# Rotary embedding of Q and K computed straight from the projection's PSUM bank on the Vector engine, without the ScalarE evacuation and the half-swap DMA

A Trainium2 kernel in raw Bass, reviewed for correctness before it was run.

## The reference

~~~python
import numpy as np
import jax
import jax.numpy as jnp
def _softmax(x, axis=-1):
    return jax.nn.softmax(x, axis=axis)
def _gelu(x):
    return jax.nn.gelu(x, approximate=True)
def _silu(x):
    return jax.nn.silu(x)
def _sigmoid(x):
    return jax.nn.sigmoid(x)
def _layernorm(x, axis=-1, eps=1e-05):
    m = jnp.mean(x, axis=axis, keepdims=True)
    v = jnp.var(x, axis=axis, keepdims=True)
    return (x - m) / jnp.sqrt(v + eps)
def _scatter_add(tgt, idx, src, axis=0):
    return tgt.at[idx].add(src)
def _segment_sum(src, seg, n):
    return jax.ops.segment_sum(src, seg, n)
kernel_name = 'mk_seq_preln_d1_jaxref_r8_d65210'
def setup_inputs(seed: int=0):
    np.random.seed(seed)
    _w = jnp.asarray
    def _L0_attn_setup():
        import jax, jax.numpy as jnp
        import numpy as np
        N_HEADS, D_MODEL, D_HEAD, SEQ, BATCH = (16, 256, 128, 256, 1)
        ATTN_SCALE = float(np.sqrt(D_HEAD))
        ROPE_BASE = 10000.0
        def _rope_cos_sin(seq_len, d_head, dtype):
            inv_freq = 1.0 / ROPE_BASE ** (jnp.arange(0, d_head, 2, dtype=jnp.float32) / d_head)
            t = jnp.arange(seq_len, dtype=jnp.float32)
            freqs = t[:, None] * inv_freq[None, :]
            return (jnp.cos(freqs).astype(dtype), jnp.sin(freqs).astype(dtype))
        def _apply_rotary(x, cos, sin):
            B, S, H, D = x.shape
            x2 = x.reshape(B, S, H, D // 2, 2)
            xr, xi = (x2[..., 0], x2[..., 1])
            c = cos[None, :, None, :]
            s = sin[None, :, None, :]
            outr = xr * c - xi * s
            outi = xr * s + xi * c
            return jnp.stack([outr, outi], axis=-1).reshape(B, S, H, D)
        key = jax.random.key(seed)
        ks = jax.random.split(key, 9)
        std = 0.02
        return {'resid_pre': jax.random.normal(ks[0], (BATCH, SEQ, D_MODEL), dtype=jnp.float32), 'W_Q': jax.random.normal(ks[1], (N_HEADS, D_MODEL, D_HEAD), dtype=jnp.float32) * std, 'W_K': jax.random.normal(ks[2], (N_HEADS, D_MODEL, D_HEAD), dtype=jnp.float32) * std, 'W_V': jax.random.normal(ks[3], (N_HEADS, D_MODEL, D_HEAD), dtype=jnp.float32) * std, 'W_O': jax.random.normal(ks[4], (N_HEADS, D_HEAD, D_MODEL), dtype=jnp.float32) * std, 'b_Q': jnp.zeros((N_HEADS, D_HEAD), dtype=jnp.float32), 'b_K': jnp.zeros((N_HEADS, D_HEAD), dtype=jnp.float32), 'b_V': jnp.zeros((N_HEADS, D_HEAD), dtype=jnp.float32), 'b_O': jnp.zeros((D_MODEL,), dtype=jnp.float32)}
    _L0_attn_in = _L0_attn_setup()
    def _L0_ffn_setup():
        import jax, jax.numpy as jnp
        import numpy as np
        DIM = 256
        HID = 704
        ZERO_POINT = 128.0
        def _qlinear(x, wq, scale):
            W = (wq.astype(jnp.float32) - ZERO_POINT) * scale[:, None]
            return jnp.einsum('bsd,hd->bsh', x, W)
        key = jax.random.key(seed)
        ks = jax.random.split(key, 7)
        B, S = (4, 256)
        sg = jax.random.uniform(ks[1], (HID,)) * (0.02 / np.sqrt(DIM)) + 0.0001
        su = jax.random.uniform(ks[3], (HID,)) * (0.02 / np.sqrt(DIM)) + 0.0001
        sd = jax.random.uniform(ks[5], (DIM,)) * (0.02 / np.sqrt(HID)) + 0.0001
        return {'x': jax.random.normal(ks[0], (B, S, DIM), dtype=jnp.float32), 'wq_gate': jax.random.randint(ks[2], (HID, DIM), 0, 32, dtype=jnp.int32), 's_gate': sg, 'wq_up': jax.random.randint(ks[4], (HID, DIM), 0, 32, dtype=jnp.int32), 's_up': su, 'wq_down': jax.random.randint(ks[6], (DIM, HID), 0, 32, dtype=jnp.int32), 's_down': sd}
    _L0_ffn_in = _L0_ffn_setup()
    _d = {'L0_attn_resid_pre': _L0_attn_in['resid_pre'], 'L0_attn_W_Q': _L0_attn_in['W_Q'], 'L0_attn_W_K': _L0_attn_in['W_K'], 'L0_attn_W_V': _L0_attn_in['W_V'], 'L0_attn_W_O': _L0_attn_in['W_O'], 'L0_attn_b_Q': _L0_attn_in['b_Q'], 'L0_attn_b_K': _L0_attn_in['b_K'], 'L0_attn_b_V': _L0_attn_in['b_V'], 'L0_attn_b_O': _L0_attn_in['b_O'], 'L0_ffn_wq_gate': _L0_ffn_in['wq_gate'], 'L0_ffn_s_gate': _L0_ffn_in['s_gate'], 'L0_ffn_wq_up': _L0_ffn_in['wq_up'], 'L0_ffn_s_up': _L0_ffn_in['s_up'], 'L0_ffn_wq_down': _L0_ffn_in['wq_down'], 'L0_ffn_s_down': _L0_ffn_in['s_down']}
    _x0 = _d['L0_attn_resid_pre']
    _d['L0_attn_resid_pre'] = jax.random.normal(jax.random.fold_in(jax.random.key(seed), 1), (4, 1024, 256), dtype=_x0.dtype)
    del _x0
    return _d
def reference(L0_attn_resid_pre, L0_attn_W_Q, L0_attn_W_K, L0_attn_W_V, L0_attn_W_O, L0_attn_b_Q, L0_attn_b_K, L0_attn_b_V, L0_attn_b_O, L0_ffn_wq_gate, L0_ffn_s_gate, L0_ffn_wq_up, L0_ffn_s_up, L0_ffn_wq_down, L0_ffn_s_down):
    def _L0_attn_ref(resid_pre, W_Q, W_K, W_V, W_O, b_Q, b_K, b_V, b_O):
        import jax, jax.numpy as jnp
        import numpy as np
        N_HEADS, D_MODEL, D_HEAD, SEQ, BATCH = (16, 256, 128, 256, 1)
        ATTN_SCALE = float(np.sqrt(D_HEAD))
        ROPE_BASE = 10000.0
        def _rope_cos_sin(seq_len, d_head, dtype):
            inv_freq = 1.0 / ROPE_BASE ** (jnp.arange(0, d_head, 2, dtype=jnp.float32) / d_head)
            t = jnp.arange(seq_len, dtype=jnp.float32)
            freqs = t[:, None] * inv_freq[None, :]
            return (jnp.cos(freqs).astype(dtype), jnp.sin(freqs).astype(dtype))
        def _apply_rotary(x, cos, sin):
            B, S, H, D = x.shape
            x2 = x.reshape(B, S, H, D // 2, 2)
            xr, xi = (x2[..., 0], x2[..., 1])
            c = cos[None, :, None, :]
            s = sin[None, :, None, :]
            outr = xr * c - xi * s
            outi = xr * s + xi * c
            return jnp.stack([outr, outi], axis=-1).reshape(B, S, H, D)
        B, S, _ = resid_pre.shape
        q = jnp.einsum('bpd,hde->bphe', resid_pre, W_Q) + b_Q
        k = jnp.einsum('bpd,hde->bphe', resid_pre, W_K) + b_K
        v = jnp.einsum('bpd,hde->bphe', resid_pre, W_V) + b_V
        cos, sin = _rope_cos_sin(S, D_HEAD, q.dtype)
        q = _apply_rotary(q, cos, sin)
        k = _apply_rotary(k, cos, sin)
        scores = jnp.einsum('bqhd,bkhd->bhqk', q, k) / ATTN_SCALE
        causal = jnp.tril(jnp.ones((S, S), dtype=bool))
        scores = jnp.where(causal[None, None], scores, jnp.zeros((), dtype=scores.dtype))
        max_v = jnp.max(jnp.abs(scores), axis=-1, keepdims=True)
        sgn = jnp.sign(scores)
        attn_w = sgn * jnp.exp(sgn * scores - max_v)
        attn = attn_w / (jnp.sum(jnp.abs(attn_w), axis=-1, keepdims=True) + 1e-06)
        z = jnp.einsum('bkhd,bhqk->bqhd', v, attn)
        out = jnp.einsum('bqhd,hdm->bqm', z, W_O) + b_O
        return out
    def _L0_ffn_ref(x, wq_gate, s_gate, wq_up, s_up, wq_down, s_down):
        import jax, jax.numpy as jnp
        import numpy as np
        DIM = 256
        HID = 704
        ZERO_POINT = 128.0
        def _qlinear(x, wq, scale):
            W = (wq.astype(jnp.float32) - ZERO_POINT) * scale[:, None]
            return jnp.einsum('bsd,hd->bsh', x, W)
        gate = _qlinear(x, wq_gate, s_gate)
        gate = jax.nn.silu(gate)
        up = _qlinear(x, wq_up, s_up)
        return _qlinear(gate * up, wq_down, s_down)
    x = L0_attn_resid_pre
    x = x + _L0_attn_ref(_layernorm(x, axis=-1), L0_attn_W_Q, L0_attn_W_K, L0_attn_W_V, L0_attn_W_O, L0_attn_b_Q, L0_attn_b_K, L0_attn_b_V, L0_attn_b_O)
    x = x + _L0_ffn_ref(_layernorm(x, axis=-1), L0_ffn_wq_gate, L0_ffn_s_gate, L0_ffn_wq_up, L0_ffn_s_up, L0_ffn_wq_down, L0_ffn_s_down)
    return x
_drawn_inputs = setup_inputs
def setup_inputs(seed=0):
    import zlib
    import numpy as np
    out = dict(_drawn_inputs(seed))
    spreads = {'L0_attn_b_Q': (0.0, 0.496),
     'L0_attn_b_K': (0.0, 0.363),
     'L0_attn_b_V': (0.0, 0.451),
     'L0_attn_b_O': (0.0, 0.1)}
    factors = {'L0_ffn_s_gate': 8.0, 'L0_ffn_s_up': 8.0, 'L0_ffn_s_down': 8.0}
    for name, (base, spread) in spreads.items():
        noise = np.random.default_rng([zlib.crc32(name.encode()), seed]).standard_normal(out[name].shape)
        drawn = base * np.exp(spread * noise) if base else spread * noise
        out[name] = jnp.asarray(drawn.astype(out[name].dtype))
    for name, factor in factors.items():
        out[name] = (out[name] * factor).astype(out[name].dtype)
    return out
~~~

## The kernel before

This version passed the check below.

Parts that the change does not touch are left out, as marked.

~~~python
from contextlib import ExitStack
import concourse.bass as bass
from concourse import mybir
ALU = mybir.AluOpType
ACT = mybir.ActivationFunctionType
AX_X = mybir.AxisListType.X
F32 = mybir.dt.float32
F32R = mybir.dt.float32r
BF16 = mybir.dt.bfloat16
I32 = mybir.dt.int32
P = 128
BATCH, SEQ, DM = 4, 1024, 256
HEADS, DH = 16, 128
HID = 704
TILES = SEQ // P
KD = DM // P
PAIRS = HEADS // 2
ITER_HEADS = 4
ITERS = HEADS // ITER_HEADS
SLOTS = ITER_HEADS * TILES
HALF = SEQ // 2
HT = -(-HID // P)
HT_AT = [min(P * t, HID - P) for t in range(HT)]
EPS_LN = 1e-5
EPS_ATTN = 1e-6
ZERO_POINT = 128.0
SCORE_SCALE = float(DH) ** -0.5
QKV_W = KD * 3 * 2 * DH
WO_W = 2 * DM
W_CHUNK = WO_W
W_CHUNKS = (QKV_W + WO_W) // W_CHUNK
GU_W = KD * 2 * HID
DN_W = HT * DM
BIAS_W = 2 * DH + 4
FIRST_SLOT = 5
CHUNKS = [-(-(i + 1) // 4) for i in range(TILES)]
CHUNKS_BEFORE = [sum(CHUNKS[:i]) for i in range(TILES)]
HEAD_CHUNKS = sum(CHUNKS)
ITER_CHUNKS = HEAD_CHUNKS * ITER_HEADS
ITER_PAIRS = SLOTS // 2
ITER_PJ = 4 * ITER_HEADS
ITER_WS = 2 * W_CHUNKS
LAST_SLOT = FIRST_SLOT + SLOTS - 1
ITER_VP = 2 * ITER_HEADS
SCORE_RING, TP_RING, RAW_RING, VRAW_RING, GU_RING, ACC_RING, Y_RING = 2, 2, 2, 1, 2, 4, 1
WS_RING, FW_RING = 2, 4
E_RING = 4
# ... lines 48 to 64 left out
def build(nc, x, w_attn, biases, bo, rope_cos, rope_sin, mask, w_gu, w_dn, s_gu, s_dn, ident, out):
    with ExitStack() as ctx:
        def sb(name, shape, dt=F32):
            return ctx.enter_context(nc.sbuf_tensor(name, shape, dt))
        def ps(name, shape, dt=F32):
            return ctx.enter_context(nc.psum_tensor(name, shape, dt))
        def sem(name):
            return ctx.enter_context(nc.semaphore(name))
# ... lines 73 to 129 left out
        ln_aggr = sem("ln_aggr")
        ln_var = sem("ln_var")
        ln_std = sem("ln_std")
        ln_rstd = sem("ln_rstd")
        xn_ready = sem("xn_ready")
        lt_ready = sem("lt_ready")
        lt_hi = sem("lt_hi")
        lt_lo = sem("lt_lo")
        pj_ready = sem("pj_ready")
        raw_ready = sem("raw_ready")
        swap_in = [sem(f"swap_in{k}") for k in range(RAW_RING)]
        parts_done = sem("parts_done")
        rot_done = sem("rot_done")
        qk_hi = sem("qk_hi")
        qk_lo = sem("qk_lo")
        vp_ready = sem("vp_ready")
        vraw_ready = sem("vraw_ready")
        v_hi = sem("v_hi")
        v_lo = sem("v_lo")
        score_ready = sem("score_ready")
# ... lines 150 to 179 left out
        CONSTS = 7
# ... lines 181 to 186 left out
        def w_split_at(slot):
# ... lines 188 to 192 left out
            return None
        def first_qk_bank(c):
            return sc[:, c // 2, 512 * (c % 2):512 * (c % 2 + 1)]
        def first_v_bank(unit):
            return zp if unit % 2 else mb
        def take_waits(eng):
# ... lines 199 to 201 left out
        def _(sp):
            for dst, src in ((id_sb[:, :], ident), (cos_t[:, :], rope_cos), (sin_t[:, :], rope_sin),
                             (bo_sb[:, :], bo),
                             (sdn_sb[:, :], s_dn), (sgu_sb[:, :, :], s_gu), (mask_sb[:, :], mask)):
                sp.dma_start(dst, src).then_inc(const_in, 16)
            def load_weights(n, m, chunk, ring):
                at, size = W_CHUNK * chunk, W_CHUNK
                sp.wait_ge(ws_lo, n + 1)
                src = w_attn[m:m + 1, :, at:at + size] if isinstance(m, int) else w_attn[bass.ds(m, 1), :, at:at + size]
                take_waits(sp)
                sp.dma_start(w_stage[:, ring, :], src.rearrange("a p n -> (a p) n")).then_inc(ws_in[ring], 16)
            def load_biases(m, ring):
                src = biases[m:m + 1, :, :] if isinstance(m, int) else biases[bass.ds(m, 1), :, :]
                sp.dma_start(bias_sb[:, ring, :], src.rearrange("a p n -> (a p) n")).then_inc(bias_in[ring], 16)
            for dst, s in ((xn, x_in), (acc[:, :, :], acc_in)):
                sp.dma_start(dst, x[0, :, :].rearrange("(t p) d -> p t d", p=P)).then_inc(s, 16)
            for m in range(2):
                load_biases(m, m)
                for chunk in range(W_CHUNKS):
                    load_weights(W_CHUNKS * m + chunk, m, chunk, chunk % WS_RING)
            def swap(n, c):
                sp.wait_ge(raw_ready, n + 1)
                sp.wait_ge(qk_lo, n + 1)
                r = c % RAW_RING
                for h in range(2):
                    sp.dma_start(swp[64 * h:64 * h + 64, r, :], raw[64 - 64 * h:128 - 64 * h, r, :])\
                        .then_inc(swap_in[r], 16)
            def slot(s, it, g, last):
                pj = pj_at(s - 1, last)
                if pj:
                    swap(it * ITER_PJ + pj[0], pj[2])
                ws = w_split_at(s + 2)
                if ws and not (last and s + 2 > LAST_SLOT):
                    k, chunk = ws
                    m = k if last else g * 2 + k + 2
                    if chunk == 0:
                        sp.wait_ge(raw_ready, it * ITER_PJ + 4 * (2 * k + 2))
                        take_waits(sp)
                        load_biases(m, k % 2)
                    load_weights(it * ITER_WS + W_CHUNKS * (k + 2) + chunk, m, chunk, chunk % WS_RING)
            with sp.Fori(0, BATCH) as b:
                for c in range(4):
                    swap(b * 64 + c, c)
                for s in range(FIRST_SLOT):
                    slot(s, b * ITERS, None, False)
                with sp.Fori(0, ITERS - 1) as g:
                    for s in range(FIRST_SLOT, FIRST_SLOT + SLOTS):
                        slot(s, b * ITERS + g, g, False)
                for s in range(FIRST_SLOT, LAST_SLOT + 1):
                    slot(s, b * ITERS + ITERS - 1, None, True)
                    if s == SLOTS + 1:
                        sp.wait_ge(tp_ready, b * ITERS * ITER_CHUNKS + ITERS * ITER_CHUNKS)
                        sp.wait_ge(sum_done, b * ITERS * SLOTS + ITERS * SLOTS + E_RING)
                        for n in range(FW_RING):
                            src = fw[n][0]
                            sp.dma_start(fw_stage[n][:, 0:src.shape[1]].bitcast(I32), src).then_inc(fw_in[n], 16)
                for n in range(FW_RING, len(fw)):
                    src = fw[n][0]
                    sp.wait_ge(fw_lo, b * len(fw) + n - FW_RING + 1)
                    sp.dma_start(fw_stage[n % FW_RING][:, 0:src.shape[1]].bitcast(I32), src).then_inc(fw_in[n % FW_RING], 16)
                x_next = x[bass.ds((b + 1) % BATCH, 1), :, :]
                sp.wait_ge(lt_ready, b * 8 + 8)
                sp.dma_start(xn, x_next.rearrange("a (t p) d -> p (a t) d", p=P)).then_inc(x_in, 16)
                for c in range(2):
                    sp.wait_ge(y_done, b * 4 + 2 * c + 2 + Y_RING)
                    take_waits(sp)
                    sp.dma_start(out[bass.ds(b, 1), HALF * c:HALF * (c + 1), :].rearrange("a (t p) d -> p (a t) d", p=P),
                                 acc[:, 4 * c:4 * c + 4, :]).then_inc(y_out, 16)
                sp.wait_ge(y_out, b * 32 + 32)
                take_waits(sp)
                sp.dma_start(acc[:, :, :], x_next.rearrange("a (t p) d -> p (a t) d", p=P)).then_inc(acc_in, 16)
            sp.wait_ge(y_out, 16 * 2 * BATCH)
            sp.wait_ge(x_in, 16 * (BATCH + 1))
            sp.wait_ge(acc_in, 16 * (BATCH + 1))
        @block.tensor
        def _(pe):
            def product(dst, stat, mov, start=True, stop=True, check=True):
                for n, (a, c) in enumerate(((0, 0), (0, 1), (1, 0))):
                    last = nc.tensor.matmul(dst, stat[a], mov[c], start=start and n == 0, stop=stop and n == 2,
# ... lines 281 to 283 left out
            def wait_bank():
                if bank_user[0]:
                    pe.wait_ge(*bank_user[0])
            def project_qk(n, ring, h, c, bank=None):
                if bank is None:
                    wait_bank()
                    bank = mb[:, :]
                mat, half = 1 - c % 2, c // 2
                for k in range(KD):
                    last = product(bank, [wqkv[:, ring, q, k, mat, DH * h:DH * (h + 1)] for q in range(2)],
                                   [xt[:, q, k, HALF * half:HALF * (half + 1)] for q in range(2)], k == 0, k == KD - 1)
                last.then_inc(pj_ready, 1)
                bank_user[0] = (raw_ready, n + 1)
            def project_v(n, ring, unit, bank=None):
                if bank is None:
                    wait_bank()
                    bank = mb
                for j in range(2):
                    t = 2 * unit + j
                    for k in range(KD):
                        last = product(bank[:, 256 * j:256 * (j + 1)], [xt[:, q, k, P * t:P * (t + 1)] for q in range(2)],
                                       [wqkv[:, ring, q, k, 2, :] for q in range(2)], k == 0, k == KD - 1)
                last.then_inc(vp_ready, 1)
                bank_user[0] = (vraw_ready, n + 1)
            def scores(tile, it):
                head, i = tile // TILES, tile % TILES
                if i in (0, 4):
                    pe.wait_ge(qk_lo, it * ITER_PJ + 4 * head + i // 2 + 2 + RAW_RING)
                pe.wait_ge(negmax_ready, it * SLOTS + tile + 1)
                keys = P * (i + 1)
                for c in range(-(-keys // 512)):
# ... lines 315 to 319 left out
            def transposes(tile, it):
                i = tile % TILES
                order = [i] + list(range(i)) if i % 2 else list(range(i + 1))
                pe.wait_ge(w_ready, it * SLOTS + tile + 1)
                for n, first, count in tile_chunks(tile):
                    pe.wait_ge(wt_lo, it * ITER_CHUNKS + n + 1)
# ... lines 326 to 389 left out
            def down(u, b):
                c, h = u // HT, u % HT
                rows = slice(P * h - HT_AT[h], P)
                pe.wait_ge(h_lo, b * 2 * HT + u + 1 + GU_RING)
                if h == 0 and c == 1:
                    pe.wait_ge(y_scaled, b * 4 + 2)
                for t in range(4):
                    last = product(tp[:, t // 2, 256 * (t % 2):256 * (t % 2 + 1)],
# ... lines 398 to 400 left out
                if h == HT - 1:
                    last.then_inc(dn_ready, 1)
            pe.wait_ge(const_in, 16 * CONSTS)
            norm_transposes(0, range(2 * KD), LN1_BANKS)
            with pe.Fori(0, BATCH) as b:
                pe.wait_ge(lt_lo, b * 8 + 4 + TP_RING)
                pe.wait_ge(ws_lo, b * (ITERS * ITER_WS) + W_CHUNKS - 1 + WS_RING)
                for c in range(4):
                    project_qk(b * 64 + c, 0, 0, c, first_qk_bank(c))
                    if c:
                        if c > 2:
                            pe.wait_ge(vraw_ready, b * 32 + c - 2)
                        project_v(b * 32 + c - 1, 0, c - 1, first_v_bank(c - 1))
                pe.wait_ge(vraw_ready, b * 32 + 2)
                project_v(b * 32 + 3, 0, 3, first_v_bank(3))
                pe.wait_ge(raw_ready, b * 64 + 4)
                for tile in range(2):
                    scores(tile, b * ITERS)
                pe.wait_ge(vraw_ready, b * 32 + 4)
                bank_user[0] = None
                for s in range(FIRST_SLOT):
                    slot(s, b * ITERS, False)
                with pe.Fori(0, ITERS - 1) as g:
                    it = b * ITERS + g
                    bank_user[0] = (vraw_ready, it * ITER_VP + vp_at(FIRST_SLOT - 1, False)[0] + 1)
# ... lines 426 to 431 left out
                norm_transposes(b * 2 + 1, range(2 * KD), LN2_BANKS)
                pe.wait_ge(lt_lo, b * 8 + 8 + TP_RING)
                pe.wait_ge(fw_lo, b * len(fw) + 2 * KD)
                gate_up(0, b)
                gate_up(1, b)
                pe.wait_ge(fw_lo, b * len(fw) + len(fw))
                for u in range(2, 2 * HT):
                    gate_up(u, b)
# ... lines 440 to 445 left out
        def _(act):
            def copy(dst, src):
                return nc.scalar.activation(dst, src, ACT.Copy)
            act.sem_inc(sum_done, E_RING)
            def weights_high(n, loads, pair_ring, chunk, ring):
                act.wait_ge(ws_in[ring], loads * 16)
                copy(w_target(pair_ring, chunk, 0), w_stage[:, ring, :]).then_inc(ws_hi, 1)
            for n in range(ITER_WS):
                weights_high(n, n // WS_RING + 1, n // W_CHUNKS, n % W_CHUNKS, n % WS_RING)
            act.wait_ge(const_in, 16 * CONSTS)
            def raw_out(n, c, head, bank=None):
                act.wait_ge(pj_ready, n + 1)
                act.wait_ge(rot_done, n + 1)
                at = 2 * DH + 2 * (head % 2) + c % 2
                nc.scalar.activation(raw[:, c % 2, :], mb[:, :] if bank is None else bank, ACT.Identity,
                                     bias=bias_sb[:, head // 2 % 2, at:at + 1]).then_inc(raw_ready, 1)
            def qk_high(n, c, ring):
                act.wait_ge(rot_done, n + 1 + RAW_RING)
                copy(qk[:, ring, c % 2, 0, HALF * (c // 2):HALF * (c // 2 + 1)], swp[:, c % 2, :]).then_inc(qk_hi, 1)
            def v_high(n, ring, unit):
                act.wait_ge(vraw_ready, n + 1)
                copy(v_sb[:, ring, 0, 2 * unit:2 * unit + 2, :], vraw[:, :, :]).then_inc(v_hi, 1)
            def signs(tile, it):
                keys = P * (tile % TILES + 1)
                act.wait_ge(sum_done, it * SLOTS + tile + 1)
                act.wait_ge(score_ready, it * SLOTS + tile + 1)
                nc.scalar.activation(sg[:, tile % E_RING, 0:keys], sc[:, tile % 2, 0:keys], ACT.Sign).then_inc(sign_ready, 1)
            def exps(tile, it):
                keys = P * (tile % TILES + 1)
                act.wait_ge(negmax_ready, it * SLOTS + tile + 1 + SCORE_RING)
                e = e_sb[:, tile % E_RING, 0:keys]
                nc.scalar.activation(e, e, ACT.Exp, bias=neg_max[:, tile % TILES:tile % TILES + 1]).then_inc(exp_ready, 1)
            def sums(tile, it):
                keys = P * (tile % TILES + 1)
                act.wait_ge(w_ready, it * SLOTS + tile + 1)
                nc.scalar.activation(sg[:, tile % E_RING, 0:keys], e_sb[:, tile % E_RING, 0:keys], ACT.Abs,
                                     accum_out=row_sum[:, tile % 16:tile % 16 + 1]).then_inc(sum_done, 1)
            def z_high(pr, it):
                act.wait_ge(z_ready, it * ITER_PAIRS + pr + 1)
                copy(zt[:, pr % 2, 0, :], zp[:, 0:256]).then_inc(z_hi, 1)
            def wt_high(tile, it):
                i = tile % TILES
                for n, first, count in tile_chunks(tile):
                    at = first + 1 - i % 2
                    act.wait_ge(tp_ready, it * ITER_CHUNKS + n + 1)
                    copy(wt[:, tile // 2 % 2, 0, at:at + count, P * (i % 2):P * (i % 2 + 1)],
                         tp[:, n % TP_RING, 0:P * count].rearrange("p (j n) -> p j n", n=P)).then_inc(wt_hi, 1)
            def slot(s, it, last):
                if s % 2 == 0 and s >= 4 and not (last and s - 4 >= SLOTS):
                    z_high((s - 4) // 2, it)
                pj = pj_at(s - 1, last)
                if pj:
                    n, head, c = pj
                    if c == 0 and head % 2 == 0:
                        act.wait_ge(bias_in[head // 2 % 2], it * 16 + 16 * (head // 4 + 1))
                    raw_out(it * ITER_PJ + n, c, head)
                if not (last and s >= SLOTS):
                    exps(s, it)
                if s >= 1 and not (last and s - 1 >= SLOTS):
                    wt_high(s - 1, it)
                    sums(s - 1, it)
                pj, vp = pj_at(s - 3, last), vp_at(s - 2, last)
                if pj:
                    n, head, c = pj
                    qk_high(it * ITER_PJ + n, c, head % 2)
                if not (last and s + 2 >= SLOTS):
                    signs(s + 2, it)
                if vp:
                    n, pair, unit = vp
                    v_high(it * ITER_VP + n, pair % 2, unit)
                ws = w_split_at(s)
                if ws:
                    k, chunk = ws
                    if chunk == W_CHUNKS - 1:
                        act.wait_ge(wo_ready, it * ITER_PAIRS + 8 * (k + 1))
                    n = W_CHUNKS * (k + 2) + chunk
                    weights_high(it * ITER_WS + n, it * (ITER_WS // WS_RING) + n // WS_RING + 1, k % 2, chunk, n % WS_RING)
            def ffn_weights_high(n, b):
                act.wait_ge(fw_in[n % FW_RING], b * (16 * len(range(n % FW_RING, len(fw), FW_RING))) + 16 * (n // FW_RING + 1))
                src, dst = fw[n]
                nc.scalar.activation(dst[0], fw_stage[n % FW_RING][:, 0:src.shape[1]].bitcast(I32), ACT.Copy,
                                     bias=-ZERO_POINT).then_inc(fw_hi, 1)
            def norm_root(ln):
                act.wait_ge(ln_var, ln + 1)
                nc.scalar.activation(rstd[:, 1, :], rstd[:, 0, :], ACT.Sqrt).then_inc(ln_std, 1)
            def norm_high(ln, ns, banks):
                for n in ns:
                    half, k = n // KD, n % KD
                    act.wait_ge(lt_ready, ln * 4 + n + 1)
                    copy(xt[:, 0, k, HALF * half:HALF * (half + 1)], banks[n % 2]).then_inc(lt_hi, 1)
            norm_root(0)
            norm_high(0, range(2 * KD), LN1_BANKS)
            with act.Fori(0, BATCH) as b:
                act.wait_ge(bias_in[0], b * 64 + 16)
                raw_out(b * 64, 0, 0, first_qk_bank(0))
                for c in range(4):
                    if c < 3:
                        raw_out(b * 64 + c + 1, c + 1, 0, first_qk_bank(c + 1))
                    v_high(b * 32 + c, 0, c)
                    qk_high(b * 64 + c, c, 0)
                for tile in range(2):
                    signs(tile, b * ITERS)
                for s in range(FIRST_SLOT):
                    slot(s, b * ITERS, False)
                with act.Fori(0, ITERS - 1) as g:
                    for s in range(FIRST_SLOT, FIRST_SLOT + SLOTS):
                        slot(s, b * ITERS + g, False)
                for s in range(FIRST_SLOT, LAST_SLOT + 1):
                    slot(s, b * ITERS + ITERS - 1, True)
# ... lines 555 to 560 left out
                def silu(u):
                    act.wait_ge(gu_ready, b * 2 * HT + u + 1)
                    act.wait_ge(h_ready, b * 2 * HT + u + 1)
                    nc.scalar.activation(raw[:, u % 2, :], sc[:, u % 2, 0:512], ACT.Silu,
                                         scale=sgu_sb[:, 0, u % HT:u % HT + 1]).then_inc(silu_ready, 1)
# ... lines 566 to 577 left out
        def _(dve):
# ... lines 579 to 584 left out
            def norm_stats(ln, src):
                for t in range(TILES):
                    nc.vector.bn_stats(stats[:, t, :], src[:, t, :]).then_inc(ln_stat, 1)
                dve.wait_ge(ln_stat, ln * TILES + TILES)
                take_waits(dve)
                for t in range(TILES):
                    nc.vector.bn_aggr(mv[:, t, :], stats[:, t, :]).then_inc(ln_aggr, 1)
                dve.wait_ge(ln_aggr, ln * TILES + TILES)
                nc.vector.tensor_scalar(rstd[:, 0, :], mv[:, :, 1], EPS_LN, None, ALU.add).then_inc(ln_var, 1)
            def norm_scale(ln, src):
                dve.wait_ge(ln_std, ln + 1)
                nc.vector.reciprocal(rstd[:, 0, :], rstd[:, 1, :]).then_inc(ln_rstd, 1)
                dve.wait_ge(ln_rstd, ln + 1)
                for t in range(TILES):
                    last = nc.vector.tensor_scalar(xn[:, t, :], src[:, t, :], mv[:, t, 0:1], rstd[:, 0, t:t + 1],
                                                   ALU.subtract, ALU.mult)
                    if t % 4 == 3:
                        last.then_inc(xn_ready, 1)
            def norm_low(ln, banks):
                for n in range(2 * KD):
                    half, k = n // KD, n % KD
                    dve.wait_ge(lt_hi, ln * 4 + n + 1)
                    at = slice(HALF * half, HALF * (half + 1))
                    low(xt[:, 1, k, at], banks[n % 2], xt[:, 0, k, at]).then_inc(lt_lo, 1)
            def rotate_parts(swaps, c):
                dve.wait_ge(swap_in[c % 2], 32 * swaps)
                half = c // 2
                nc.vector.tensor_tensor(raw[:, c % 2, :], raw[:, c % 2, :], cos_t[:, HALF * half:HALF * (half + 1)], ALU.mult)
                nc.vector.tensor_tensor(swp[:, c % 2, :], swp[:, c % 2, :], sin_t[:, HALF * half:HALF * (half + 1)],
                                        ALU.mult).then_inc(parts_done, 1)
            def qk_low(n, c, ring):
                dve.wait_ge(qk_hi, n + 1)
                at = slice(HALF * (c // 2), HALF * (c // 2 + 1))
                low(qk[:, ring, c % 2, 1, at], swp[:, c % 2, :], qk[:, ring, c % 2, 0, at]).then_inc(qk_lo, 1)
            def v_bias(n, ring, bank=None):
                dve.wait_ge(vp_ready, n + 1)
                dve.wait_ge(v_lo, n + 1)
                for j in range(2):
                    last = nc.vector.tensor_tensor(vraw[:, j, :], (mb if bank is None else bank)[:, 256 * j:256 * (j + 1)], bias_sb[:, ring, 0:2 * DH], ALU.add)
                last.then_inc(vraw_ready, 1)
            def maxima(tile, it):
# ... lines 626 to 629 left out
                nc.vector.tensor_tensor_reduce(e_sb[:, ring, 0:keys], sc[:, tile % 2, 0:keys], sg[:, ring, 0:keys],
                                               SCORE_SCALE, 0.0, ALU.mult, ALU.max, row_max[:, i:i + 1]).then_inc(abs_ready, 1)
            def negate(tile, it):
                i = tile % TILES
                dve.wait_ge(abs_ready, it * SLOTS + tile + 1)
                nc.vector.tensor_scalar(neg_max[:, i:i + 1], row_max[:, i:i + 1], -1.0, None, ALU.mult).then_inc(negmax_ready, 1)
            def denominators(pr, it):
                at = 2 * pr % 16
                dve.wait_ge(sum_done, it * SLOTS + 2 * pr + 2 + E_RING)
                nc.vector.tensor_scalar(den[:, at:at + 2], row_sum[:, at:at + 2], EPS_ATTN, None, ALU.add).then_inc(den_ready, 1)
            def reciprocals(pr, it):
                at = 2 * pr % 16
# ... lines 642 to 663 left out
            def slot(s, it, last):
# ... lines 665 to 674 left out
                if vp:
                    n, pair, unit = vp
                    if unit == 0:
                        dve.wait_ge(bias_in[pair % 2], it * 16 + 16 * (pair // 2 + 1))
                    v_bias(it * ITER_VP + n, pair % 2)
                if not (last and s + 1 >= SLOTS):
                    negate(s + 1, it)
                if projected_out:
                    reciprocals((s - 4) // 2, it)
                pj = pj_at(s - 2, last)
                if pj:
                    n, head, c = pj
                    rotate_parts(it * (ITER_PJ // 2) + n // 2 + 1, c)
                if s >= 1 and not (last and s - 1 >= SLOTS):
                    wt_low(s - 1, it)
                pj = pj_at(s - 3, last)
                if pj:
                    n, head, c = pj
                    qk_low(it * ITER_PJ + n, c, head % 2)
            def ffn_weights_low(n, b):
                dve.wait_ge(fw_hi, b * len(fw) + n + 1)
                src, dst = fw[n]
                nc.vector.scalar_tensor_tensor(dst[1], fw_stage[n % FW_RING][:, 0:src.shape[1]].bitcast(I32), ZERO_POINT,
                                               dst[0].bitcast(F32), ALU.subtract, ALU.subtract).then_inc(fw_lo, 1)
            dve.wait_ge(x_in, 16)
            norm_stats(0, xn)
            norm_scale(0, xn)
            norm_low(0, LN1_BANKS)
            with dve.Fori(0, BATCH) as b:
                dve.wait_ge(bias_in[0], b * 64 + 16)
                dve.wait_ge(y_done, b * 4 + Y_RING)
                v_bias(b * 32, 0, first_v_bank(0))
                for c in range(4):
                    rotate_parts(b * 32 + c // 2 + 1, c)
                    if c < 3:
                        v_bias(b * 32 + c + 1, 0, first_v_bank(c + 1))
                    qk_low(b * 64 + c, c, 0)
                maxima(0, b * ITERS)
                negate(0, b * ITERS)
                dve.wait_ge(acc_in, b * 16 + 16)
                for t in range(TILES):
                    last = nc.vector.tensor_tensor(acc[:, t, :], acc[:, t, :], bo_sb[:, :], ALU.add)
                last.then_inc(acc_init, 1)
                dve.wait_ge(acc_init, b + 1)
                for s in range(FIRST_SLOT):
# ... lines 720 to 733 left out
                def hidden(u):
                    dve.wait_ge(silu_ready, b * 2 * HT + u + 1)
                    dve.wait_ge(h_lo, b * 2 * HT + u + 1)
                    nc.vector.scalar_tensor_tensor(swp[:, u % 2, :], sc[:, u % 2, 512:1024], sgu_sb[:, 1, u % HT:u % HT + 1],
                                                   raw[:, u % 2, :], ALU.mult, ALU.mult).then_inc(h_ready, 1)
                def output(c):
                    dve.wait_ge(dn_ready, b * 2 + c + 1)
                    for j in range(2):
# ... lines 742 to 747 left out
                        rows = acc[:, 4 * c + 2 * j:4 * c + 2 * j + 2, :]
                        nc.vector.tensor_tensor(rows, rows, vraw[:, :, :], ALU.add).then_inc(y_done, 1)
                for u in range(HT + 2):
                    hidden(u)
# ... lines 752 to 754 left out
                norm_stats(b * 2 + 2, xn)
                for u in range(HT + 3, 2 * HT):
                    if u == HT + 5:
                        norm_scale(b * 2 + 2, xn)
                    hidden(u)
                norm_low(b * 2 + 2, LN1_BANKS)
                output(1)
        @block.gpsimd
        def _(pool):
            for s, depth in ((rot_done, RAW_RING), (v_lo, VRAW_RING), (h_lo, GU_RING), (ws_lo, WS_RING)):
                pool.sem_inc(s, depth)
            for r in range(2):
                for q in range(2):
                    nc.gpsimd.memset(wt[:, r, q, 0, 0:P].bitcast(F32), 0.0).then_inc(zero_done, 1)
            def weights_low(n, pair_ring, chunk, ring):
                pool.wait_ge(ws_hi, n + 1)
                nc.gpsimd.tensor_tensor(w_target(pair_ring, chunk, 1), w_stage[:, ring, :],
                                        w_target(pair_ring, chunk, 0).bitcast(F32), ALU.subtract).then_inc(ws_lo, 1)
            for n in range(ITER_WS):
                weights_low(n, n // W_CHUNKS, n % W_CHUNKS, n % WS_RING)
            pool.wait_ge(const_in, 16 * CONSTS)
            def mask_signs(tile, it):
                i = tile % TILES
                diag = sg[:, tile % E_RING, P * i:P * (i + 1)]
                pool.wait_ge(sign_ready, it * SLOTS + tile + 1)
                nc.gpsimd.tensor_tensor(diag, diag, mask_sb[:, :], ALU.mult).then_inc(sign_masked, 1)
            def rotate_add(n, c):
                pool.wait_ge(parts_done, n + 1)
                nc.gpsimd.tensor_tensor(swp[:, c % 2, :], swp[:, c % 2, :], raw[:, c % 2, :], ALU.add).then_inc(rot_done, 1)
            def v_low(n, ring, unit):
                pool.wait_ge(v_hi, n + 1)
                at = slice(2 * unit, 2 * unit + 2)
                nc.gpsimd.tensor_tensor(v_sb[:, ring, 1, at, :], vraw[:, :, :], v_sb[:, ring, 0, at, :].bitcast(F32),
                                        ALU.subtract).then_inc(v_lo, 1)
            def weights(tile, it):
                keys = P * (tile % TILES + 1)
                pool.wait_ge(exp_ready, it * SLOTS + tile + 1)
                e = e_sb[:, tile % E_RING, 0:keys]
                nc.gpsimd.tensor_tensor(e, e, sg[:, tile % E_RING, 0:keys], ALU.mult).then_inc(w_ready, 1)
            def slot(s, it, last):
                if not (last and s >= SLOTS):
                    weights(s, it)
                pj = pj_at(s - 2, last)
                if pj:
                    n, head, c = pj
                    rotate_add(it * ITER_PJ + n, c)
                vp = vp_at(s - 2, last)
                if vp:
                    n, pair, unit = vp
                    v_low(it * ITER_VP + n, pair % 2, unit)
                ws = w_split_at(s)
                if ws:
                    k, chunk = ws
                    n = W_CHUNKS * (k + 2) + chunk
                    weights_low(it * ITER_WS + n, k % 2, chunk, n % WS_RING)
                if not (last and s + 2 >= SLOTS):
                    mask_signs(s + 2, it)
            with pool.Fori(0, BATCH) as b:
                for c in range(4):
                    v_low(b * 32 + c, 0, c)
                    rotate_add(b * 64 + c, c)
                for tile in range(2):
                    mask_signs(tile, b * ITERS)
                for s in range(FIRST_SLOT):
                    slot(s, b * ITERS, False)
                with pool.Fori(0, ITERS - 1) as g:
                    for s in range(FIRST_SLOT, FIRST_SLOT + SLOTS):
                        slot(s, b * ITERS + g, False)
                for s in range(FIRST_SLOT, LAST_SLOT + 1):
                    slot(s, b * ITERS + ITERS - 1, True)
                for u in range(2 * HT):
                    pool.wait_ge(h_hi, b * 2 * HT + u + 1)
                    nc.gpsimd.tensor_tensor(h_hl[1][:, u % HT, :], swp[:, u % 2, :], h_hl[0][:, u % HT, :].bitcast(F32),
                                            ALU.subtract).then_inc(h_lo, 1)
def kernel(L0_attn_resid_pre, L0_attn_W_Q, L0_attn_W_K, L0_attn_W_V, L0_attn_W_O, L0_attn_b_Q, L0_attn_b_K, L0_attn_b_V,
           L0_attn_b_O, L0_ffn_wq_gate, L0_ffn_s_gate, L0_ffn_wq_up, L0_ffn_s_up, L0_ffn_wq_down, L0_ffn_s_down):
# ... lines 831 to 849 left out
    cos, sin = np.cos(freqs).astype(np.float32), np.sin(freqs).astype(np.float32)
    gate, up = [np.asarray(w).T.reshape(KD, P, HID) for w in (L0_ffn_wq_gate, L0_ffn_wq_up)]
    w_gu = np.stack([gate, up], axis=1).transpose(2, 0, 1, 3).reshape(P, GU_W)
    hidden = np.concatenate([np.arange(a, a + P) for a in HT_AT])
    w_dn = np.asarray(L0_ffn_wq_down).T[hidden].reshape(HT, P, DM).transpose(1, 0, 2).reshape(P, DN_W)
    s_gu = np.stack([np.asarray(s)[hidden].reshape(HT, P).T for s in (L0_ffn_s_gate, L0_ffn_s_up)], axis=1)
    s_dn = np.broadcast_to(np.asarray(L0_ffn_s_down).reshape(1, -1), (P, DM))
    arrays = {
        "x": L0_attn_resid_pre, "w_attn": w_attn, "biases": biases, "bo": bo,
        "rope_cos": np.concatenate([cos, cos]), "rope_sin": np.concatenate([-sin, sin]),
        "mask": np.tril(np.ones((P, P), np.float32)).astype(ml_dtypes.bfloat16),
        "w_gu": w_gu, "w_dn": w_dn, "s_gu": s_gu, "s_dn": s_dn, "ident": np.eye(P, dtype=np.float32),
    }
    arrays = {n: np.ascontiguousarray(a) for n, a in arrays.items()}
    nc = bacc.Bacc("TRN2", target_bir_lowering=False, num_devices=1)
    aps = [nc.dram_tensor(n, a.shape, mybir.dt.from_np(a.dtype), kind="ExternalInput").ap() for n, a in arrays.items()]
    out = nc.dram_tensor("out", (BATCH, SEQ, DM), F32, kind="ExternalOutput").ap()
    build(nc, *aps, out)
    return run(nc, [arrays], core_ids=[0]).results[0]["out"]
~~~

## The change

The Q/K projection used to leave PSUM through a ScalarE bias add into `raw`. Two DMAs then swapped its halves into `swp`, and the Vector engine multiplied both by the cosine and sine tables. Now `rotate_parts` does this with three `scalar_tensor_tensor` instructions that read the PSUM bank, add the bias and multiply by the table, the two sine products being written to the opposite partition half. The sine table changes its sign order to match, `parts_done` takes over from `raw_ready` as the bank release, and each later stage of the rotation moves one slot earlier.

~~~diff
--- before.py
+++ after.py
@@ -135,10 +135,8 @@
         lt_ready = sem("lt_ready")
         lt_hi = sem("lt_hi")
         lt_lo = sem("lt_lo")
         pj_ready = sem("pj_ready")
-        raw_ready = sem("raw_ready")
-        swap_in = [sem(f"swap_in{k}") for k in range(RAW_RING)]
         parts_done = sem("parts_done")
         rot_done = sem("rot_done")
         qk_hi = sem("qk_hi")
         qk_lo = sem("qk_lo")
@@ -218,31 +216,19 @@
             for m in range(2):
                 load_biases(m, m)
                 for chunk in range(W_CHUNKS):
                     load_weights(W_CHUNKS * m + chunk, m, chunk, chunk % WS_RING)
-            def swap(n, c):
-                sp.wait_ge(raw_ready, n + 1)
-                sp.wait_ge(qk_lo, n + 1)
-                r = c % RAW_RING
-                for h in range(2):
-                    sp.dma_start(swp[64 * h:64 * h + 64, r, :], raw[64 - 64 * h:128 - 64 * h, r, :])\
-                        .then_inc(swap_in[r], 16)
             def slot(s, it, g, last):
-                pj = pj_at(s - 1, last)
-                if pj:
-                    swap(it * ITER_PJ + pj[0], pj[2])
                 ws = w_split_at(s + 2)
                 if ws and not (last and s + 2 > LAST_SLOT):
                     k, chunk = ws
                     m = k if last else g * 2 + k + 2
                     if chunk == 0:
-                        sp.wait_ge(raw_ready, it * ITER_PJ + 4 * (2 * k + 2))
+                        sp.wait_ge(parts_done, it * ITER_PJ + 4 * (2 * k + 2))
                         take_waits(sp)
                         load_biases(m, k % 2)
                     load_weights(it * ITER_WS + W_CHUNKS * (k + 2) + chunk, m, chunk, chunk % WS_RING)
             with sp.Fori(0, BATCH) as b:
-                for c in range(4):
-                    swap(b * 64 + c, c)
                 for s in range(FIRST_SLOT):
                     slot(s, b * ITERS, None, False)
                 with sp.Fori(0, ITERS - 1) as g:
                     for s in range(FIRST_SLOT, FIRST_SLOT + SLOTS):
@@ -292,9 +278,9 @@
                 for k in range(KD):
                     last = product(bank, [wqkv[:, ring, q, k, mat, DH * h:DH * (h + 1)] for q in range(2)],
                                    [xt[:, q, k, HALF * half:HALF * (half + 1)] for q in range(2)], k == 0, k == KD - 1)
                 last.then_inc(pj_ready, 1)
-                bank_user[0] = (raw_ready, n + 1)
+                bank_user[0] = (parts_done, n + 1)
             def project_v(n, ring, unit, bank=None):
                 if bank is None:
                     wait_bank()
                     bank = mb
@@ -412,9 +398,9 @@
                             pe.wait_ge(vraw_ready, b * 32 + c - 2)
                         project_v(b * 32 + c - 1, 0, c - 1, first_v_bank(c - 1))
                 pe.wait_ge(vraw_ready, b * 32 + 2)
                 project_v(b * 32 + 3, 0, 3, first_v_bank(3))
-                pe.wait_ge(raw_ready, b * 64 + 4)
+                pe.wait_ge(parts_done, b * 64 + 4)
                 for tile in range(2):
                     scores(tile, b * ITERS)
                 pe.wait_ge(vraw_ready, b * 32 + 4)
                 bank_user[0] = None
@@ -452,16 +438,10 @@
                 copy(w_target(pair_ring, chunk, 0), w_stage[:, ring, :]).then_inc(ws_hi, 1)
             for n in range(ITER_WS):
                 weights_high(n, n // WS_RING + 1, n // W_CHUNKS, n % W_CHUNKS, n % WS_RING)
             act.wait_ge(const_in, 16 * CONSTS)
-            def raw_out(n, c, head, bank=None):
-                act.wait_ge(pj_ready, n + 1)
+            def qk_high(n, c, ring):
                 act.wait_ge(rot_done, n + 1)
-                at = 2 * DH + 2 * (head % 2) + c % 2
-                nc.scalar.activation(raw[:, c % 2, :], mb[:, :] if bank is None else bank, ACT.Identity,
-                                     bias=bias_sb[:, head // 2 % 2, at:at + 1]).then_inc(raw_ready, 1)
-            def qk_high(n, c, ring):
-                act.wait_ge(rot_done, n + 1 + RAW_RING)
                 copy(qk[:, ring, c % 2, 0, HALF * (c // 2):HALF * (c // 2 + 1)], swp[:, c % 2, :]).then_inc(qk_hi, 1)
             def v_high(n, ring, unit):
                 act.wait_ge(vraw_ready, n + 1)
                 copy(v_sb[:, ring, 0, 2 * unit:2 * unit + 2, :], vraw[:, :, :]).then_inc(v_hi, 1)
@@ -492,20 +472,14 @@
                          tp[:, n % TP_RING, 0:P * count].rearrange("p (j n) -> p j n", n=P)).then_inc(wt_hi, 1)
             def slot(s, it, last):
                 if s % 2 == 0 and s >= 4 and not (last and s - 4 >= SLOTS):
                     z_high((s - 4) // 2, it)
-                pj = pj_at(s - 1, last)
-                if pj:
-                    n, head, c = pj
-                    if c == 0 and head % 2 == 0:
-                        act.wait_ge(bias_in[head // 2 % 2], it * 16 + 16 * (head // 4 + 1))
-                    raw_out(it * ITER_PJ + n, c, head)
                 if not (last and s >= SLOTS):
                     exps(s, it)
                 if s >= 1 and not (last and s - 1 >= SLOTS):
                     wt_high(s - 1, it)
                     sums(s - 1, it)
-                pj, vp = pj_at(s - 3, last), vp_at(s - 2, last)
+                pj, vp = pj_at(s - 2, last), vp_at(s - 2, last)
                 if pj:
                     n, head, c = pj
                     qk_high(it * ITER_PJ + n, c, head % 2)
                 if not (last and s + 2 >= SLOTS):
@@ -535,15 +509,11 @@
                     copy(xt[:, 0, k, HALF * half:HALF * (half + 1)], banks[n % 2]).then_inc(lt_hi, 1)
             norm_root(0)
             norm_high(0, range(2 * KD), LN1_BANKS)
             with act.Fori(0, BATCH) as b:
-                act.wait_ge(bias_in[0], b * 64 + 16)
-                raw_out(b * 64, 0, 0, first_qk_bank(0))
                 for c in range(4):
-                    if c < 3:
-                        raw_out(b * 64 + c + 1, c + 1, 0, first_qk_bank(c + 1))
+                    qk_high(b * 64 + c, c, 0)
                     v_high(b * 32 + c, 0, c)
-                    qk_high(b * 64 + c, c, 0)
                 for tile in range(2):
                     signs(tile, b * ITERS)
                 for s in range(FIRST_SLOT):
                     slot(s, b * ITERS, False)
@@ -605,14 +575,19 @@
                     half, k = n // KD, n % KD
                     dve.wait_ge(lt_hi, ln * 4 + n + 1)
                     at = slice(HALF * half, HALF * (half + 1))
                     low(xt[:, 1, k, at], banks[n % 2], xt[:, 0, k, at]).then_inc(lt_lo, 1)
-            def rotate_parts(swaps, c):
-                dve.wait_ge(swap_in[c % 2], 32 * swaps)
-                half = c // 2
-                nc.vector.tensor_tensor(raw[:, c % 2, :], raw[:, c % 2, :], cos_t[:, HALF * half:HALF * (half + 1)], ALU.mult)
-                nc.vector.tensor_tensor(swp[:, c % 2, :], swp[:, c % 2, :], sin_t[:, HALF * half:HALF * (half + 1)],
-                                        ALU.mult).then_inc(parts_done, 1)
+            def rotate_parts(n, c, head, bank=None):
+                dve.wait_ge(pj_ready, n + 1)
+                dve.wait_ge(qk_lo, n + 1)
+                bank = mb[:, :] if bank is None else bank
+                at, cols = 2 * DH + 2 * (head % 2) + c % 2, slice(HALF * (c // 2), HALF * (c // 2 + 1))
+                for dst, table, a, z in ((0, cos_t, 0, P), (DH // 2, sin_t, 0, DH // 2), (0, sin_t, DH // 2, P)):
+                    target = raw if table is cos_t else swp
+                    last = nc.vector.scalar_tensor_tensor(target[dst:dst + z - a, c % 2, :], bank[a:z],
+                                                          bias_sb[a:z, head // 2 % 2, at:at + 1], table[a:z, cols],
+                                                          ALU.add, ALU.mult)
+                last.then_inc(parts_done, 1)
             def qk_low(n, c, ring):
                 dve.wait_ge(qk_hi, n + 1)
                 at = slice(HALF * (c // 2), HALF * (c // 2 + 1))
                 low(qk[:, ring, c % 2, 1, at], swp[:, c % 2, :], qk[:, ring, c % 2, 0, at]).then_inc(qk_lo, 1)
@@ -680,15 +655,17 @@
                 if not (last and s + 1 >= SLOTS):
                     negate(s + 1, it)
                 if projected_out:
                     reciprocals((s - 4) // 2, it)
-                pj = pj_at(s - 2, last)
+                pj = pj_at(s - 1, last)
                 if pj:
                     n, head, c = pj
-                    rotate_parts(it * (ITER_PJ // 2) + n // 2 + 1, c)
+                    if c == 0 and head % 2 == 0:
+                        dve.wait_ge(bias_in[head // 2 % 2], it * 16 + 16 * (head // 4 + 1))
+                    rotate_parts(it * ITER_PJ + n, c, head)
                 if s >= 1 and not (last and s - 1 >= SLOTS):
                     wt_low(s - 1, it)
-                pj = pj_at(s - 3, last)
+                pj = pj_at(s - 2, last)
                 if pj:
                     n, head, c = pj
                     qk_low(it * ITER_PJ + n, c, head % 2)
             def ffn_weights_low(n, b):
@@ -702,13 +679,13 @@
             norm_low(0, LN1_BANKS)
             with dve.Fori(0, BATCH) as b:
                 dve.wait_ge(bias_in[0], b * 64 + 16)
                 dve.wait_ge(y_done, b * 4 + Y_RING)
-                v_bias(b * 32, 0, first_v_bank(0))
+                rotate_parts(b * 64, 0, 0, first_qk_bank(0))
                 for c in range(4):
-                    rotate_parts(b * 32 + c // 2 + 1, c)
                     if c < 3:
-                        v_bias(b * 32 + c + 1, 0, first_v_bank(c + 1))
+                        rotate_parts(b * 64 + c + 1, c + 1, 0, first_qk_bank(c + 1))
+                    v_bias(b * 32 + c, 0, first_v_bank(c))
                     qk_low(b * 64 + c, c, 0)
                 maxima(0, b * ITERS)
                 negate(0, b * ITERS)
                 dve.wait_ge(acc_in, b * 16 + 16)
@@ -760,9 +737,9 @@
                 norm_low(b * 2 + 2, LN1_BANKS)
                 output(1)
         @block.gpsimd
         def _(pool):
-            for s, depth in ((rot_done, RAW_RING), (v_lo, VRAW_RING), (h_lo, GU_RING), (ws_lo, WS_RING)):
+            for s, depth in ((v_lo, VRAW_RING), (h_lo, GU_RING), (ws_lo, WS_RING)):
                 pool.sem_inc(s, depth)
             for r in range(2):
                 for q in range(2):
                     nc.gpsimd.memset(wt[:, r, q, 0, 0:P].bitcast(F32), 0.0).then_inc(zero_done, 1)
@@ -793,9 +770,9 @@
                 nc.gpsimd.tensor_tensor(e, e, sg[:, tile % E_RING, 0:keys], ALU.mult).then_inc(w_ready, 1)
             def slot(s, it, last):
                 if not (last and s >= SLOTS):
                     weights(s, it)
-                pj = pj_at(s - 2, last)
+                pj = pj_at(s - 1, last)
                 if pj:
                     n, head, c = pj
                     rotate_add(it * ITER_PJ + n, c)
                 vp = vp_at(s - 2, last)
@@ -810,10 +787,10 @@
                 if not (last and s + 2 >= SLOTS):
                     mask_signs(s + 2, it)
             with pool.Fori(0, BATCH) as b:
                 for c in range(4):
+                    rotate_add(b * 64 + c, c)
                     v_low(b * 32 + c, 0, c)
-                    rotate_add(b * 64 + c, c)
                 for tile in range(2):
                     mask_signs(tile, b * ITERS)
                 for s in range(FIRST_SLOT):
                     slot(s, b * ITERS, False)
@@ -855,9 +832,9 @@
     s_gu = np.stack([np.asarray(s)[hidden].reshape(HT, P).T for s in (L0_ffn_s_gate, L0_ffn_s_up)], axis=1)
     s_dn = np.broadcast_to(np.asarray(L0_ffn_s_down).reshape(1, -1), (P, DM))
     arrays = {
         "x": L0_attn_resid_pre, "w_attn": w_attn, "biases": biases, "bo": bo,
-        "rope_cos": np.concatenate([cos, cos]), "rope_sin": np.concatenate([-sin, sin]),
+        "rope_cos": np.concatenate([cos, cos]), "rope_sin": np.concatenate([sin, -sin]),
         "mask": np.tril(np.ones((P, P), np.float32)).astype(ml_dtypes.bfloat16),
         "w_gu": w_gu, "w_dn": w_dn, "s_gu": s_gu, "s_dn": s_dn, "ident": np.eye(P, dtype=np.float32),
     }
     arrays = {n: np.ascontiguousarray(a) for n, a in arrays.items()}
~~~

## The check

The check is the build for the chip, then a run in the instruction-level simulator with its race detector on. The run must end, and the outputs must be finite and agree with the reference within bounds. The ways it can end:

A. it passes
B. a data race: two accesses to the same memory (SBUF, PSUM or DRAM) that nothing orders, a PSUM bank conflict among them
C. a semaphore race: a wait that different increments can meet, or an increment or clear that is not ordered with a wait and can change what the wait sees
D. deadlock or hang: instructions wait on each other for ever, whether the build finds the cycle, the simulator stops, or the run times out
E. NaN or inf turns up in an output or on the way
F. wrong values: finite, but they differ from the reference by more than the check allows
G. a read of memory that was never written or still holds another tile's data, or an access out of bounds
H. the build refuses the kernel: no space, an operand or instruction that the hardware rules do not allow, or a check of the builder such as low-precision accumulation
I. the chip stops the program with an error

## The review, before the run

**Rotation values.** The old code made `swp[0:64]` from `raw[64:128]` times `-sin`, and `swp[64:128]` from `raw[0:64]` times `sin`. The new tuple `(0, sin_t, DH // 2, P)` reads bank, bias and table at 64:128, where the table now holds `-sin`, and writes 0:64. `(DH // 2, sin_t, 0, DH // 2)` reads 0:64 with `+sin` and writes 64:128. Op order `ALU.add, ALU.mult` gives (x + b)·t as before. All shapes are [128,512] or [64,512].

**Operand rules.** Each instruction has one PSUM tensor, one SBUF tensor and a pointer scalar. Both SBUF operands start at `a`, so the different-quadrant trouble in the Trainium skill's "VectorE: DVE Perf Modes" does not arise. Only the output shifts, between partitions 0 and 64. `bank[a:z]` slices an AP with one index, which should act as in NumPy.

**Reuse of `raw` and `swp`.** `dve.wait_ge(qk_lo, n + 1)`, with `qk_lo` starting at RAW_RING = 2, means `qk_low(n-2)` has finished. That followed `qk_hi`, `rot_done` and so the Pool's reads. DVE waits on itself here, but `qk_low(n-2)` is always issued earlier. In a slot, `rotate_parts` takes `pj_at(s - 1)` and `qk_low` takes `pj_at(s - 2)`; even with projections in consecutive slots, `qk_low(n-2)` lies one slot back.

**Batch start.** DVE runs rp0 rp1 vb0 ql0 rp2 vb1 ql1 rp3 vb2 ql2 vb3 ql3. PE runs q0 q1 v0 q2 v1 q3 [vraw 1] v2 [vraw 2] v3. Pool alternates `rotate_add(c)`, `v_low(c)`; ACT alternates `qk_high(c)`, `v_high(c)`. `vb1` needs `v_low(0)`, which needs `rotate_add(0)` and `v_high(0)`, both served by rp0 and vb0. No cycle. PE waits `parts_done` for b*64+4 before `scores` overwrites the four `sc` banks.

**Bank `mb`.** `bank_user[0] = (parts_done, n + 1)` is signalled by the third, in-order read, so all three reads are covered. Before LN2, `scores` for head 15 at i = 4 has waited for all sixteen `qk_lo` of the iteration.

**Counts.** `rot_done` loses its two initial increments and its wait loses `RAW_RING`. `parts_done` rises 64 per batch with no offset, matching every `n + 1`. SP's last wait, it*16 + 16 with it = 4b+3, is 64(b+1), and it is reached.

**Lost ScalarE waits.** ACT no longer waits `pj_ready` before `weights_high` overwrites `wqkv`. SP waits `parts_done` for 8k+8 before the bias load and chunk 0, and ACT waits `ws_in` for that load, so PE's last Q/K read is still ordered. That wait also covers DVE's bias reads.

**`qk` written a slot earlier.** Head h+2 shares a ring with head h, whose last `scores` is seen by ACT in `signs` at slot 8h+5. Head 1 cannot project before slot 0. If the left-out schedule repeats per head, head h+2 starts no earlier than 8h+8 and is copied from 8h+10.

**FFN sharing.** `silu` writes `raw` after ACT has seen the last `rot_done`. The next batch's `rotate_parts` follows `dn_ready`, behind which lie all `h_lo`, so readers of `swp` are finished.

**Slot deadlock.** The release moved from ACT to DVE, after `negate` and `reciprocals`. `negate` waits only on DVE's own `abs_ready`, and `reciprocals` follows `denominators` on DVE. `maxima(s+1)` needs the previous slot's mask. Pool's `v_low` behind `rotate_add` would cycle with `v_bias` only if V and Q/K projections shared a slot, with V units adjacent.

**Least trust.** The bank release inside `slot` on DVE, because `pj_at`, `vp_at` and PE's slot body are not shown.

A 86%, B 4%, C 1%, D 4%, E 0.5%, F 1.5%, G 0.5%, H 2%, I 0.5%

Forecast: A

## The result

The version passed the check.

## Which parts matter

Each of these was run through the same check:

- the change without its part at lines 139 to 232 (from `raw_ready = sem("raw_ready")`) of the kernel before: deadlocked ("DeadlockException: Deadlock detected! / simulate(): machine quiescent with 19 timeline(s) still parked — deadlock: /   core 0 I-1014: parked on DeviceAcquire { device: Engine { engine: PE, component: WAIT_STAGE }, role: OTHER, parts: DeviceParts { mask: 65535, mode: 0 } }")

## Why

The version passed. The one partial run settles one point, and the rest, apart from what stands under Not settled, is read from lines.

**The handshake must go as a whole.** The only increments of `raw_ready` sat on the ScalarE activation in `raw_out`, which the change deletes. The part run without covers the two semaphore declarations, `def swap` and the call `swap(it * ITER_PJ + pj[0], pj[2])` in SP's `slot`. Kept, that call stands ahead of `load_weights` in the same slot and begins with `sp.wait_ge(raw_ready, n + 1)`. Nothing raises that semaphore any more, so SP parks at its first swap and its later weight loads are never issued.

ACT's `weights_high` would then wait at `act.wait_ge(ws_in[ring], loads * 16)` for loads standing behind SP's parked wait. That run deadlocked with 19 timelines parked. The message names PE in its wait stage. Which wait PE stood at is not shown, and the chain from SP to PE is read from the code.

**Bank release.** The projection bank now has three DVE reads. Only the last instruction carries `last.then_inc(parts_done, 1)`, and PE uses `bank_user[0] = (parts_done, n + 1)`. Because the third read comes last in DVE order, the wait covers all three. An increment on the first instruction would let PE rewrite the bank under the two sine reads; not run.

**Reuse of `raw` and `swp`.** SP's old wait on `qk_lo` moved to DVE as `dve.wait_ge(qk_lo, n + 1)`. The wait `4 * head + i // 2 + 2 + RAW_RING` in `scores` shows that the count runs two ahead, so n + 1 means `qk_low(n-2)` is done. That step waited on `qk_hi`, whose ACT copy waited on `rot_done`, so Pool has finished reading that ring entry of `raw` and `swp`. DVE cannot block itself at the batch head, because `qk_low(0)` is issued before `rotate_parts` of c = 2, and `qk_low(1)` before c = 3.

**Semaphore offsets.** `rot_done` lost its initial `RAW_RING` increments and its wait in `qk_high` lost the same term. Keeping the initial increments alone would let `qk_high` pass two rotations early; not run. `parts_done` rises by 64 per batch from zero, which fits every b*64 and it*ITER_PJ term.

**Values.** Rows 64:128 of the bank go to rows 0:64 of `swp`, multiplied by rows 64:128 of the table. The table must therefore hold `-sin` in its second half, and `np.concatenate([sin, -sin])` does. The old order would flip the sign of both sine terms; not run.

**Lost ScalarE waits.** ACT used to see `pj_ready` before overwriting `wqkv`. Now SP waits `parts_done` at it*ITER_PJ + 4 * (2 * k + 2) before the bias load and the chunk loads of weight pair k + 2. ACT then waits `ws_in` for those loads, so PE's Q/K projection reads of the old weights come first. The same wait protects the bias reads in `rotate_parts`.

**Not settled.** PE's slot body, `pj_at` and `vp_at` are left out. That the release moved onto DVE closes no cycle inside a slot rests on the passing run, not on printed lines. No run isolates the sine table, the `rot_done` offsets or the one-slot shift.

## On a chip

The result says nothing about speed on a chip. By the Trainium skill's "VectorE: DVE Perf Modes", no rotation instruction has two SBUF tensor inputs in different quadrants, and the second and third instructions, whose start quadrants change, would be held until earlier Vector instructions finish. That is a model on a skill page, and no run on a chip is shown.

## The review in hindsight

The forecast was right. The step that decided it was tracing each removed wait to what replaces it: `qk_lo` on DVE for reuse of `raw` and `swp`, `parts_done` for the bank, and SP's `parts_done` wait plus `ws_in` for the weights. The batch-start interleaving was also written out engine by engine, which closed the likeliest deadlock there.

The review put least trust in the bank release inside `slot`, whose schedule is left out, and left it open instead of claiming proof. It checked the offsets of `rot_done` and `parts_done` but did not say that `raw_ready` had lost its only producer together with all its waiters. The run without that part deadlocked, which fits SP parking at the kept wait, though the message does not name SP.

## What to carry to other kernels

When a change removes a stage that increments a semaphore, check that every wait on it goes or is moved in the same change, and that what each such wait ordered is still ordered. In the run with the old swap still waiting on `raw_ready`, the kernel deadlocked, and the message as printed named PE, not the queue that held the orphaned wait. Read such a message as naming one parked engine, and look for a wait that nothing increments.
